# A change to a kernel

A Trainium2 kernel in raw Bass. Each change is traced through the code before it is run; then its result is given, and at the end why.

## The inputs

The reference program's inputs, by name, type and shape:

~~~text
L0_attn_x: float32 [1, 2048, 128]
L0_attn_Wq: float32 [128, 1024]
L0_attn_bq: float32 [1024]
L0_attn_Wk: float32 [128, 1024]
L0_attn_bk: float32 [1024]
L0_attn_Wv: float32 [128, 1024]
L0_attn_bv: float32 [1024]
L0_attn_Wo: float32 [1024, 128]
L0_attn_bo: float32 [128]
L0_ffn_gate_w: float32 [128, 8]
L0_ffn_w1: float32 [8, 128, 512]
L0_ffn_b1: float32 [8, 512]
L0_ffn_w2: float32 [8, 512, 128]
L0_ffn_b2: float32 [8, 128]
~~~

## The kernel

This version passes the check below. Parts that the changes do not touch are left out, as marked.

~~~python
import math
from contextlib import ExitStack
import numpy as np
import concourse.bass as bass
from concourse import mybir
ALU = mybir.AluOpType
ACT = mybir.ActivationFunctionType
F32 = mybir.dt.float32
F32R = mybir.dt.float32r
U32 = mybir.dt.uint32
P = 128
T, D = 2048, 128
H, DH = 16, 64
HD = H * DH
E, F = 8, 512
EPS = 1e-5
DEN_MIN = 1e-6
NC = T // P
SC = 4
NS = NC // SC
ST = SC * P
NP = H // 2
VW = DH + 1
CS = 2 * VW
GH = 4
NG = H // GH
FB = F // P
EJ = 2
QK_JOBS = 2 * NP
KN_JOBS = 2 * SC
BIG_JOBS = QK_JOBS + KN_JOBS
V_JOBS = 2 * SC
GROUPS = SC * NG
YT_AT, TANH_AT = 11, 2
STEPS = EJ * NS
def moe_block(nc, x, Wq, bq, Wk, bk, Wv, bv, Wo, bo, gate_w, w1, b1, w2, b2,
              c_rot, c_mask, c_ident, c_iota, out):
    with ExitStack() as ctx:
        def sb(name, shape, dt=F32):
            return ctx.enter_context(nc.sbuf_tensor(name, shape, dt))
        def sem(name):
            return ctx.enter_context(nc.semaphore(name))
        ps = ctx.enter_context(nc.psum_tensor("ps", [P, 8, 512], F32))
        x_sb = sb("x_sb", [P, NC, D])
        w_hi = [sb(f"w_hi{k}", [P, HD], F32R) for k in range(3)]
        w_lo = [sb(f"w_lo{k}", [P, HD], F32R) for k in range(3)]
        wo_sb = sb("wo_sb", [P, NP, D])
        gate_sb = sb("gate_sb", [P, E])
        gate_hi = sb("gate_hi", [P, E], F32R)
        gate_lo = sb("gate_lo", [P, E], F32R)
        brows = sb("brows", [2 * NP + E * FB, P])
        bcols = sb("bcols", [P, 2 * NP + E * FB])
        bv_all = sb("bv_all", [P, HD])
        bo_all = sb("bo_all", [P, D])
        b2_sb = sb("b2_sb", [E, D])
        rot = sb("rot", [P, 2, NC])
        mask = sb("mask", [P, 2 * P])
        ident = sb("ident", [P, P])
        iota = sb("iota", [P, E])
        neg_half = sb("neg_half", [P, NC])
        mv = sb("mv", [P, NC, 2])
        st6 = sb("st6", [P, NC, 6])
        rstd = sb("rstd", [P, NC])
        veps = sb("veps", [P, NC])
        xh = sb("xh", [P, SC, D])
        xT_hi = sb("xT_hi", [P, ST], F32R)
        xT_lo = sb("xT_lo", [P, ST], F32R)
        qT = sb("qT", [P, NP, ST])
        kT = sb("kT", [P, NP, ST])
        kn = sb("kn", [P, SC, HD])
        w_in = [kn[:, k, :] for k in range(3)]
        vb = sb("vb", [P, 2, HD // 2])
        vcs = sb("vcs", [P, SC, H, 2, VW])
        cs4 = sb("cs4", [P, 2, SC])
# ... lines 75 to 97 left out
        gap = sb("gap", [P, SC])
        th = sb("th", [P, SC])
# ... lines 100 to 117 left out
        bT_ok = sem("bT_ok")
        whi_ok = sem("whi_ok")
        wlo_ok = sem("wlo_ok")
        var1 = sem("var1")
        rstd1_ok = sem("rstd1_ok")
# ... lines 123 to 133 left out
        xh_ok = sem("xh_ok")
        xT_ps = sem("xT_ps")
        xThi_ok = sem("xThi_ok")
        xTlo_ok = sem("xTlo_ok")
        big_ps = sem("big_ps")
        big_ok = sem("big_ok")
        v_ps = sem("v_ps")
        v_add = sem("v_add")
        v_cos = sem("v_cos")
        v_sin = sem("v_sin")
        cs_ok = sem("cs_ok")
        vone = sem("vone")
        sc_ps = sem("sc_ps")
        am_ok = sem("am_ok")
        o_ps = sem("o_ps")
        tc_ok = sem("tc_ok")
# ... lines 150 to 152 left out
        on_ok = sem("on_ok")
# ... lines 154 to 165 left out
        gap_ok = sem("gap_ok")
        th_ok = sem("th_ok")
# ... lines 168 to 185 left out
        def _(sp):
            xv = x.rearrange("a (c p) d -> p (a c) d", p=P)
            sp.dma_start(x_sb[:, 0:SC, :], xv[:, 0:SC, :]).then_inc(x_in[0], 16)
            sp.dma_start(w_in[1], Wk).then_inc(wl_in[1], 16)
            sp.dma_start(w_in[0], Wq).then_inc(wl_in[0], 16)
            sp.dma_start(w_in[2], Wv).then_inc(wl_in[2], 16)
            for k in range(1, NS):
                sp.dma_start(x_sb[:, k * SC:(k + 1) * SC, :], xv[:, k * SC:(k + 1) * SC, :]).then_inc(x_in[k], 16)
            sp.dma_start(wo_sb[:], Wo.rearrange("(b p) n -> p b n", p=P)).then_inc(c_in, 16)
            for j in range(EJ):
                sp.dma_start(w1_in[:, j, :], w1[j]).then_inc(w1_load[j], 16)
                sp.dma_start(w2_sb[:, j, :, :], w2[j].rearrange("(b p) d -> p b d", p=P)).then_inc(w2_load[j], 16)
            with sp.Fori(1, E // EJ) as i:
                for j in range(EJ):
                    sp.wait_ge(w1hi_ok, i * EJ + (j + 1 - EJ))
                    sp.wait_ge(w1lo_ok, i * EJ + (j + 1 - EJ))
                    sp.dma_start(w1_in[:, j, :], w1[bass.ds(i * EJ + j, 1), :, :].rearrange("e d f -> d (e f)")
                                 ).then_inc(w1_load[j], 16)
                    sp.wait_ge(y_ps, i * STEPS + (j + 1 - EJ) * NS)
                    sp.dma_start(w2_sb[:, j, :, :], w2[bass.ds(i * EJ + j, 1), :, :].rearrange("e (b p) d -> p (e b) d", p=P)
                                 ).then_inc(w2_load[j], 16)
            ov = out.rearrange("a (c p) d -> p (a c) d", p=P)
            for k in range(NS):
                sp.wait_ge(y_ok, E * NS - NS + k + 1)
                sp.dma_start(ov[:, k * SC:(k + 1) * SC, :], acc[:, k * SC:(k + 1) * SC, :]).then_inc(stored, 16)
            sp.wait_ge(stored, 16 * NS)
        @block.gpsimd
        def _(pool):
            pool.memset(neg_half[:], -0.5).then_inc(memsets, 1)
            pool.memset(state[:], 0.0).then_inc(memsets, 1)
            pool.wait_ge(memsets, 2)
            for k in range(NS):
                pool.wait_ge(var1, k + 1)
                pool.tensor_tensor(rstd[:, k * SC:(k + 1) * SC], veps[:, k * SC:(k + 1) * SC],
                                   neg_half[:, 0:SC], ALU.pow).then_inc(rstd1_ok, 1)
            def normalise(i, c):
                pool.wait_ge(rden_ok, i * SC + c + 1)
                if c >= 2:
                    pool.wait_ge(oT_ps, i * 2 * SC + 2 * (c - 1))
                pool.tensor_tensor(on[:, c % 2, :, :], tcs[:, c % 2, :, 0:DH],
                                   rden[:, c % 2, :, None].broadcast_to([P, H, DH]), ALU.mult
                                   ).then_inc(on_ok, 1)
            def tail(i):
                pool.wait_ge(var2, i + 1)
                pool.tensor_tensor(rstd2[:], veps2[:], neg_half[:, 0:SC], ALU.pow).then_inc(rstd2_ok, 1)
                pool.wait_ge(yThi_ok, i + 1)
                pool.tensor_copy(yTall[:, 0, bass.ds(i * ST, ST)], f32(yT_hi[:])).then_inc(yT_all, 1)
                pool.wait_ge(yTlo_ok, i + 1)
                pool.tensor_copy(yTall[:, 1, bass.ds(i * ST, ST)], f32(yT_lo[:])).then_inc(yT_all, 1)
            for c in range(SC):
                normalise(0, c)
            with pool.Fori(1, NS) as i:
                tail(i - 1)
                for c in range(SC):
                    if c < 2:
                        pool.wait_ge(oT_ps, (i - 1) * 2 * SC + 2 * (c + SC - 1))
                    normalise(i, c)
            tail(NS - 1)
        @block.scalar
        def _(act):
            act.dma_start(brows[0:NP, :], bq.rearrange("(r p) -> r p", p=P)).then_inc(brow_in, 16)
            act.dma_start(brows[NP:2 * NP, :], bk.rearrange("(r p) -> r p", p=P)).then_inc(brow_in, 16)
            act.dma_start(brows[2 * NP:, :], b1.rearrange("e (b p) -> (e b) p", p=P)).then_inc(brow_in, 16)
            act.dma_start(ident[:], c_ident).then_inc(brow_in, 16)
            act.dma_start(rot[:], c_rot.rearrange("p (a c) -> p a c", a=2)).then_inc(c_in, 16)
            act.dma_start(mask[:], c_mask).then_inc(c_in, 16)
# ... lines 252 to 257 left out
            act.activation(warm[:], neg_half[:, 0:1], ACT.Gelu)
            for k in (1, 0, 2):
                act.wait_ge(wl_in[k], 16)
                act.activation(w_hi[k][:], w_in[k], ACT.Copy).then_inc(whi_ok, 1)
                if k == 1:
                    act.wait_ge(bT_ps, 1)
                    act.activation(bcols[:], ps[:, 6, 0:2 * NP + E * FB], ACT.Copy).then_inc(bT_ok, 1)
                    act.wait_ge(xT_ps, 1)
                    act.activation(xT_hi[:], ps[:, 4, :], ACT.Copy).then_inc(xThi_ok, 1)
            act.wait_ge(c_in, 16 * 8)
            act.activation(gate_hi[:], gate_sb[:], ACT.Copy).then_inc(whi_ok, 1)
            act.wait_ge(bT_ok, 1)
            def turn_out(i, c):
                for half in range(2):
                    act.wait_ge(oT_ps, i * 2 * SC + 2 * c + half + 1)
                    act.activation(oT[:, c % 2, half * 4:half * 4 + 4, :],
                                   ps[:, 6 + half, :].rearrange("p (a b) -> p a b", b=P), ACT.Copy
                                   ).then_inc(oT_ok, 1)
            def front(i, tail):
                for j in range(QK_JOBS):
                    act.wait_ge(big_ps, i * BIG_JOBS + j + 1)
                    dst = (kT if j < NP else qT)[:, j % NP, :]
                    col = (NP if j < NP else 0) + j % NP
                    act.activation(dst, ps[:, j % 4, :], ACT.Relu, bias=bcols[:, col:col + 1]).then_inc(big_ok, 1)
                    if tail and j == YT_AT:
                        act.wait_ge(yT_ps, i)
                        act.activation(yT_hi[:], ps[:, 6, :], ACT.Copy).then_inc(yThi_ok, 1)
                for m in range(KN_JOBS):
                    act.wait_ge(big_ps, i * BIG_JOBS + QK_JOBS + m + 1)
                    act.activation(kn[:, m // 2, (m % 2) * 512:(m % 2) * 512 + 512], ps[:, (QK_JOBS + m) % 4, :],
                                   ACT.Copy).then_inc(big_ok, 1)
                    act.wait_ge(v_add, i * V_JOBS + m + 1)
                    if m == 0:
                        act.wait_ge(cs_ok, i + 1)
                    act.activation(vcs[:, m // 2, (m % 2) * 8:(m % 2) * 8 + 8, 0, 0:DH],
                                   vb[:, m % 2, :].rearrange("p (h d) -> p h d", d=DH), ACT.Copy,
                                   scale=cs4[:, 0, m // 2:m // 2 + 1]).then_inc(v_cos, 1)
                    if tail and m == TANH_AT:
                        act.wait_ge(gap_ok, i)
                        act.activation(th[:], gap[:], ACT.Tanh, scale=0.5).then_inc(th_ok, 1)
            def comb_turned(i):
                act.wait_ge(cT_ps, i + 1)
                act.activation(combT[:], ps[0:E, 7, :].rearrange("p (a b) -> p a b", b=P), ACT.Copy).then_inc(cT_ok, 1)
            def attention(i, tail):
                for n in range(GROUPS):
                    c, g = n // NG, n % NG
                    act.wait_ge(o_ps, i * GROUPS + n + 1)
                    if n >= 2:
                        act.wait_ge(tcs_ok, i * GROUPS + n - 1)
                    act.activation(tc[:, n % 2, :, :, :],
                                   ps[:, 2 + 2 * (n % 2):4 + 2 * (n % 2), 0:2 * CS]
                                   .rearrange("p a (b s v) -> p a b s v", b=2, s=2)[:, :, :, 0, :],
                                   ACT.Copy, scale=cs4[:, 0, c:c + 1]).then_inc(tc_ok, 1)
                    if tail and n == 0:
                        comb_turned(i - 1)
                    if g == 2 and c >= 1:
                        turn_out(i, c - 1)
            front(0, False)
            attention(0, False)
            with act.Fori(1, NS) as i:
                turn_out(i - 1, SC - 1)
                act.wait_ge(xT_ps, i + 1)
                act.activation(xT_hi[:], ps[:, 4, :], ACT.Copy).then_inc(xThi_ok, 1)
                front(i, True)
                attention(i, True)
            turn_out(NS - 1, SC - 1)
            act.wait_ge(yT_ps, NS)
            act.activation(yT_hi[:], ps[:, 6, :], ACT.Copy).then_inc(yThi_ok, 1)
            act.wait_ge(gap_ok, NS)
            act.activation(th[:], gap[:], ACT.Tanh, scale=0.5).then_inc(th_ok, 1)
            comb_turned(NS - 1)
            with act.Fori(0, E // EJ) as i:
                act.activation(b1_now[:], bcols[:, bass.ds(i * EJ * FB + 2 * NP, EJ * FB)], ACT.Copy).then_inc(b1_ok, 1)
                act.wait_ge(b1_ok, i + 1)
                for j in range(EJ):
                    act.wait_ge(w1_load[j], i * 16 + 16)
                    act.activation(w1_hi[:, j, :], w1_in[:, j, :], ACT.Copy).then_inc(w1hi_ok, 1)
                for n in range(STEPS):
                    j = n // NS
                    if n >= 2:
                        act.wait_ge(y_ps, i * STEPS + n - 1)
                    for b in range(FB):
                        act.wait_ge(h_ps, (i * STEPS + n) * FB + b + 1)
                        bank = (n * FB + b) % 4
                        act.activation(hT[:, n % 2, b, :], ps[:, bank, :], ACT.Gelu,
                                       bias=b1_now[:, j * FB + b:j * FB + b + 1]).then_inc(h_ok, 1)
                act.wait_ge(h_ok, i * STEPS * FB + STEPS * FB)
        @block.vector
        def _(dve):
            def norm1_stats(k):
                dve.wait_ge(x_in[k], 16)
                for c in range(k * SC, (k + 1) * SC):
                    last = dve.bn_stats(st6[:, c, :], x_sb[:, c, :])
                last.then_inc(bn1_ok, 1)
                dve.wait_ge(bn1_ok, k + 1)
                for c in range(k * SC, (k + 1) * SC):
                    last = dve.bn_aggr(mv[:, c, :], st6[:, c, :])
                last.then_inc(mv1_ok, 1)
                dve.wait_ge(mv1_ok, k + 1)
                dve.tensor_scalar(veps[:, k * SC:(k + 1) * SC], mv[:, k * SC:(k + 1) * SC, 1], EPS, None, ALU.add
                                  ).then_inc(var1, 1)
            def normed(i):
                for c in range(SC):
                    dve.tensor_scalar(xh[:, c, :], x_sb[:, bass.ds(i * SC + c, 1), :].rearrange("p a d -> p (a d)"),
                                      mv[:, bass.ds(i * SC + c, 1), 0], rstd[:, bass.ds(i * SC + c, 1)],
                                      ALU.subtract, ALU.mult).then_inc(xh_ok, 1)
            def low_half(k, count):
                dve.wait_ge(whi_ok, count)
                dve.tensor_tensor(w_lo[k][:], w_in[k], f32(w_hi[k][:]), ALU.subtract).then_inc(wlo_ok, 1)
            def angles(i):
                dve.tensor_copy(cs4[:], rot[:, :, bass.ds(i * SC, SC)]).then_inc(cs_ok, 1)
            def x_low(i):
                dve.wait_ge(xThi_ok, i + 1)
                dve.tensor_tensor(xT_lo[:], ps[:, 4, :], f32(xT_hi[:]), ALU.subtract).then_inc(xTlo_ok, 1)
            def ones_columns(i):
                dve.wait_ge(cs_ok, i + 1)
                for c in range(SC):
                    for s in range(2):
                        last = dve.tensor_copy(vcs[:, c, :, s, DH], cs4[:, s, c:c + 1].broadcast_to([P, H]))
                last.then_inc(vone, 1)
            def values(i, m):
                dve.wait_ge(v_ps, i * V_JOBS + m + 1)
                if m >= 2:
                    dve.wait_ge(v_cos, i * V_JOBS + m - 1)
                    dve.wait_ge(v_sin, i * V_JOBS + m - 1)
                dve.tensor_tensor(vb[:, m % 2, :], ps[:, 4 + m % 2, :], bv_all[:, (m % 2) * 512:(m % 2) * 512 + 512],
                                  ALU.add).then_inc(v_add, 1)
                dve.wait_ge(v_add, i * V_JOBS + m + 1)
                dve.tensor_scalar(vcs[:, m // 2, (m % 2) * 8:(m % 2) * 8 + 8, 1, 0:DH],
                                  vb[:, m % 2, :].rearrange("p (h d) -> p h d", d=DH),
                                  cs4[:, 1, m // 2:m // 2 + 1], None, ALU.mult).then_inc(v_sin, 1)
            def masked(i, n):
                dve.wait_ge(sc_ps, i * GROUPS + n + 1)
                if n >= 2:
                    dve.wait_ge(o_ps, i * GROUPS + n - 1)
                dve.tensor_tensor(am[:, n % 2, :, :], ps[:, 0:2, 0:2 * P],
                                  mask[:, None, :].broadcast_to([P, 2, 2 * P]), ALU.mult).then_inc(am_ok, 1)
            def taken(i, n):
                c, g = n // NG, n % NG
                ob = ps[:, 2 + 2 * (n % 2):4 + 2 * (n % 2), :]
                if g == 0 and c >= 2:
                    dve.wait_ge(on_ok, i * SC + c - 1)
                dve.wait_ge(tc_ok, i * GROUPS + n + 1)
                dve.tensor_tensor(state[:, 2 * g:2 * g + 2, :], ob[:, :, 2 * CS:3 * CS],
                                  state[:, 2 * g:2 * g + 2, :], ALU.add).then_inc(st_ok, 1)
                for r in range(2):
                    last = dve.scalar_tensor_tensor(
                        out=tcs[:, c % 2, g * GH + r:(g + 1) * GH:2, :],
                        in0=ob[:, r, 0:2 * CS].rearrange("p (b s v) -> p b s v", b=2, s=2)[:, :, 1, :],
                        scalar=cs4[:, 1, c:c + 1], in1=tc[:, n % 2, r, :, :],
                        op0=ALU.mult, op1=ALU.add)
                last.then_inc(tcs_ok, 1)
                if g == NG - 1:
                    dve.wait_ge(tcs_ok, i * GROUPS + n + 1)
                    dve.tensor_scalar(dmax[:, c % 2, :], tcs[:, c % 2, :, DH], DEN_MIN, None, ALU.max
                                      ).then_inc(dmax_ok, 1)
                    dve.wait_ge(dmax_ok, i * SC + c + 1)
                    dve.reciprocal(rden[:, c % 2, :], dmax[:, c % 2, :]).then_inc(rden_ok, 1)
            def residual(i, c):
                dve.wait_ge(wo_ps, i * SC + c + 1)
                dve.tensor_tensor(x2[:, c, :], ps[:, 7, 0:D], x2[:, c, :], ALU.add).then_inc(x2_ok, 1)
            def norm2(i):
                residual(i, SC - 1)
                dve.wait_ge(x2_ok, i * SC + SC)
                dve.memset(holder[:], 0.0)
                for c in range(SC):
                    last = dve.bn_stats(st62[:, c, :], x2[:, c, :])
                last.then_inc(bn2_ok, 1)
                dve.wait_ge(bn2_ok, i + 1)
                dve.memset(holder[:], 0.0)
                for c in range(SC):
                    last = dve.bn_aggr(mv2[:, c, :], st62[:, c, :])
                last.then_inc(mv2_ok, 1)
                dve.wait_ge(mv2_ok, i + 1)
                dve.tensor_scalar(veps2[:], mv2[:, :, 1], EPS, None, ALU.add).then_inc(var2, 1)
            def normed2(i):
                dve.wait_ge(rstd2_ok, i + 1)
                for c in range(SC):
                    last = dve.tensor_scalar(yh[:, c, :], x2[:, c, :], mv2[:, c, 0:1], rstd2[:, c:c + 1],
                                             ALU.subtract, ALU.mult)
                last.then_inc(yh_ok, 1)
            def y_low(i):
                dve.wait_ge(yThi_ok, i + 1)
                dve.tensor_tensor(yT_lo[:], ps[:, 6, :], f32(yT_hi[:]), ALU.subtract).then_inc(yTlo_ok, 1)
            def best_two(i):
                dve.wait_ge(lg_ps, i + 1)
                dve.tensor_copy(lg[:], ps[:, 7, 0:SC * E].rearrange("p (c e) -> p c e", e=E)).then_inc(lg_ok, 1)
                dve.wait_ge(lg_ok, i + 1)
                dve.memset(holder[:], 0.0)
                for c in range(SC):
                    last = dve.max(top[:, c, :], lg[:, c, :])
                last.then_inc(top_ok, 1)
                dve.wait_ge(top_ok, i + 1)
                dve.tensor_tensor(gap[:], top[:, :, 0], top[:, :, 1], ALU.subtract).then_inc(gap_ok, 1)
                for c in range(SC):
                    last = dve.max_index(idx[:, c, :], top[:, c, :], lg[:, c, :])
                last.then_inc(idx_ok, 1)
                dve.wait_ge(idx_ok, i + 1)
                dve.tensor_copy(idxf[:], idx[:, :, 0:2])
            def combine(i):
                dve.wait_ge(th_ok, i + 1)
                dve.tensor_scalar(wts[:, 0, :], th[:], 0.5, 0.5, ALU.mult, ALU.add)
                dve.tensor_scalar(wts[:, 1, :], th[:], -0.5, 0.5, ALU.mult, ALU.add).then_inc(wts_ok, 1)
                dve.wait_ge(wts_ok, i + 1)
                for c in range(SC):
                    dve.tensor_scalar(hot[:, c, :], iota[:], idxf[:, c, 1:2], wts[:, 1, c:c + 1],
                                      ALU.is_equal, ALU.mult)
                    last = dve.tensor_scalar(comb[:, c, :], iota[:], idxf[:, c, 0:1], wts[:, 0, c:c + 1],
                                             ALU.is_equal, ALU.mult)
                last.then_inc(hot_ok, 1)
                dve.wait_ge(hot_ok, i + 1)
                dve.tensor_tensor(comb[:], comb[:], hot[:], ALU.add).then_inc(comb_ok, 1)
                dve.wait_ge(comb_ok, i + 1)
                dve.tensor_copy(comb_all[:, bass.ds(i * SC, SC), :], comb[:])
            def open_sum(i):
                dve.wait_ge(b2_ps, i + 1)
                dve.tensor_tensor(acc[:, bass.ds(i * SC, SC), :], ps[:, 6, :].rearrange("p (c d) -> p c d", d=D),
                                  x2[:], ALU.add).then_inc(acc0_ok, 1)
            def open_residual(i):
                dve.tensor_tensor(x2[:], x_sb[:, bass.ds(i * SC, SC), :],
                                  bo_all[:, None, :].broadcast_to([P, SC, D]), ALU.add).then_inc(x2_open, 1)
            def attention(i, tail):
                for n in range(GROUPS + 1):
                    if n < GROUPS:
                        masked(i, n)
                    if n == 1:
                        if tail:
                            open_sum(i - 1)
                            dve.wait_ge(acc0_ok, i)
                        open_residual(i)
                        if not tail:
                            for k in range(1, NS):
                                norm1_stats(k)
                    if n >= 1:
                        taken(i, n - 1)
                    if n % NG == 3 and n >= NG:
                        if n // NG == 1:
                            dve.wait_ge(x2_open, i + 1)
                        residual(i, n // NG - 1)
            norm1_stats(0)
            low_half(1, 1)
            dve.wait_ge(rstd1_ok, 1)
            normed(0)
            low_half(0, 2)
            x_low(0)
            low_half(2, 3)
            dve.wait_ge(whi_ok, 4)
            dve.tensor_tensor(gate_lo[:], gate_sb[:], f32(gate_hi[:]), ALU.subtract).then_inc(wlo_ok, 1)
            angles(0)
            ones_columns(0)
            for m in range(V_JOBS):
                values(0, m)
            dve.wait_ge(memsets, 2)
            attention(0, False)
            dve.wait_ge(rstd1_ok, NS)
            with dve.Fori(1, NS) as i:
                normed(i)
                angles(i)
                x_low(i)
                norm2(i - 1)
                ones_columns(i)
                normed2(i - 1)
                y_low(i - 1)
                values(i, 0)
                values(i, 1)
                best_two(i - 1)
                values(i, 2)
                values(i, 3)
                combine(i - 1)
                for m in range(4, V_JOBS):
                    values(i, m)
                attention(i, True)
            norm2(NS - 1)
            normed2(NS - 1)
            y_low(NS - 1)
            best_two(NS - 1)
            combine(NS - 1)
            open_sum(NS - 1)
            dve.wait_ge(acc0_ok, NS)
# ... lines 537 to 552 left out
        def _(pe):
            mm = pe.matmul
            def split3(o, a, b, part_a, part_b):
                mm(o, part_a(a[0]), part_b(b[0]), start=True, stop=False)
                mm(o, part_a(a[0]), part_b(b[1]), start=False, stop=False)
                return mm(o, part_a(a[1]), part_b(b[0]), start=False, stop=True)
            def turn_x(i):
                for c in range(SC):
                    pe.wait_ge(xh_ok, i * SC + c + 1)
                    last = pe.transpose(ps[:, 4, c * P:(c + 1) * P], xh[:, c, :], ident[:])
                last.then_inc(xT_ps, 1)
            def front(i, tail):
                pe.wait_ge(xThi_ok, i + 1)
                pe.wait_ge(xTlo_ok, i + 1)
                for j in range(QK_JOBS):
                    w = 1 if j < NP else 0
                    if not tail and j == 0:
                        pe.wait_ge(bT_ok, 1)
                    if not tail and j % NP == 0:
                        pe.wait_ge(whi_ok, 1 + j // NP)
                        pe.wait_ge(wlo_ok, 1 + j // NP)
                    if j >= 4:
                        pe.wait_ge(big_ok, i * BIG_JOBS + j - 3)
                    b = j % NP
                    split3(ps[:, j % 4, :], (w_hi[w], w_lo[w]), (xT_hi, xT_lo),
                           lambda t: t[:, b * P:(b + 1) * P], lambda t: t[:]).then_inc(big_ps, 1)
                    if tail and j == 2:
                        project(i - 1, SC - 1)
                    if tail and j == YT_AT:
                        turn_y(i - 1)
                if tail:
                    gate(i - 1)
                else:
                    pe.wait_ge(whi_ok, 4)
                    pe.wait_ge(wlo_ok, 4)
                for m in range(V_JOBS):
                    c, half = m // 2, m % 2
                    if m >= 2:
                        pe.wait_ge(v_add, i * V_JOBS + m - 1)
                    split3(ps[:, 4 + m % 2, :], (xT_hi, xT_lo), (w_hi[2], w_lo[2]),
                           lambda t: t[:, c * P:(c + 1) * P], lambda t: t[:, half * 512:half * 512 + 512]
                           ).then_inc(v_ps, 1)
                    j = QK_JOBS + m
                    pe.wait_ge(big_ok, i * BIG_JOBS + j - 3)
                    for q in range(4):
                        last = pe.transpose(ps[:, j % 4, q * P:(q + 1) * P],
                                            kT[:, half * 4 + q, c * P:(c + 1) * P], ident[:])
                    last.then_inc(big_ps, 1)
                    if tail and m == V_JOBS - 1:
                        turn_comb(i - 1)
                pe.wait_ge(big_ok, i * BIG_JOBS + BIG_JOBS)
                pe.wait_ge(v_add, i * V_JOBS + V_JOBS)
            def scores(i, n):
                if n == 0:
                    pe.wait_ge(c_in, 16 * 8)
                c, g = n // NG, n % NG
                if n >= 1:
                    pe.wait_ge(am_ok, i * GROUPS + n)
                for h in range(g * GH, (g + 1) * GH):
                    r = slice(64 * (h % 2), 64 * (h % 2) + 64)
                    col = (h % GH) // 2 * P
                    last = mm(ps[:, h % 2, col:col + P], kT[r, h // 2, c * P:(c + 1) * P],
                              qT[r, h // 2, c * P:(c + 1) * P], start=True, stop=True)
                last.then_inc(sc_ps, 1)
            def outputs(i, n):
                c, g = n // NG, n % NG
                pe.wait_ge(am_ok, i * GROUPS + n + 1)
                if n >= 2:
                    pe.wait_ge(tcs_ok, i * GROUPS + n - 1)
                    pe.wait_ge(st_ok, i * GROUPS + n - 1)
                if c >= 1:
                    pe.wait_ge(st_ok, i * GROUPS + n - NG + 1)
                if g == 0:
                    pe.wait_ge(v_cos, i * V_JOBS + 2 * c + 2)
                    pe.wait_ge(v_sin, i * V_JOBS + 2 * c + 2)
                    pe.wait_ge(vone, i + 1)
                vh = lambda h: vcs[:, c, h, :, :].rearrange("p s v -> p (s v)")
                for h in range(g * GH, (g + 1) * GH):
                    q, r = h % GH // 2, h % 2
                    mm(ps[:, 2 + 2 * (n % 2) + r, q * CS:(q + 1) * CS], am[:, n % 2, r, q * P:(q + 1) * P],
                       vh(h), start=(q == 0), stop=False, skip_group_check=True)
                for h in range(g * GH, (g + 1) * GH):
                    q, r = h % GH // 2, h % 2
                    rows = slice(64 * r, 64 * r + 64)
                    mm(ps[:, 2 + 2 * (n % 2) + r, q * CS:(q + 1) * CS], qT[rows, h // 2, c * P:(c + 1) * P],
                       state[rows, h // 2, :], start=False, stop=True, skip_group_check=True)
                for h in range(g * GH, (g + 1) * GH):
                    q, r = h % GH // 2, h % 2
                    last = mm(ps[64 * r:64 * r + 64, 2 + 2 * (n % 2) + q, 2 * CS:3 * CS],
                              kn[:, c, h * DH:(h + 1) * DH], vh(h), start=True, stop=True, skip_group_check=True)
                last.then_inc(o_ps, 1)
            def turn_out(i, c):
                pe.wait_ge(on_ok, i * SC + c + 1)
                for half in range(2):
                    if half == 1 and c >= 1:
                        pe.wait_ge(x2_ok, i * SC + c)
                    for q in range(4):
                        pr = half * 4 + q
                        last = pe.transpose(ps[:, 6 + half, q * P:(q + 1) * P],
                                            on[:, c % 2, 2 * pr:2 * pr + 2, :].rearrange("p h d -> p (h d)"),
                                            ident[:])
                    last.then_inc(oT_ps, 1)
            def project(i, c):
                pe.wait_ge(oT_ok, i * 2 * SC + 2 * c + 2)
                for pr in range(NP):
                    last = mm(ps[:, 7, 0:D], oT[:, c % 2, pr, :], wo_sb[:, pr, :], start=(pr == 0), stop=(pr == NP - 1))
                last.then_inc(wo_ps, 1)
            def turn_y(i):
                pe.wait_ge(yh_ok, i + 1)
                for c in range(SC):
                    last = pe.transpose(ps[:, 6, c * P:(c + 1) * P], yh[:, c, :], ident[:])
                last.then_inc(yT_ps, 1)
            def gate(i):
                pe.wait_ge(yThi_ok, i + 1)
                pe.wait_ge(yTlo_ok, i + 1)
                for c in range(SC):
                    last = split3(ps[:, 7, c * E:(c + 1) * E], (yT_hi, yT_lo), (gate_hi, gate_lo),
                                  lambda t: t[:, c * P:(c + 1) * P], lambda t: t[:])
                last.then_inc(lg_ps, 1)
            def turn_comb(i):
                pe.wait_ge(comb_ok, i + 1)
                for c in range(SC):
                    last = pe.transpose(ps[0:E, 7, c * P:(c + 1) * P], comb[:, c, :], ident[:])
                last.then_inc(cT_ps, 1)
            def biases(i):
                pe.wait_ge(cT_ok, i + 1)
                for c in range(SC):
                    last = mm(ps[:, 6, c * D:(c + 1) * D], combT[:, c, :], b2_sb[:], start=True, stop=True)
                last.then_inc(b2_ps, 1)
            def attention(i, tail):
                for n in range(GROUPS + 1):
                    if n < GROUPS:
                        scores(i, n)
                    if n >= 1:
                        outputs(i, n - 1)
                    if tail and n == 1:
                        biases(i - 1)
                    if n % NG == 2 and n >= NG:
                        if n // NG == 1 and tail:
                            pe.wait_ge(acc0_ok, i)
                        turn_out(i, n // NG - 1)
                    if n % NG == 3 and n >= NG:
                        project(i, n // NG - 1)
            pe.wait_ge(brow_in, 16 * 4)
            pe.transpose(ps[:, 6, 0:2 * NP + E * FB], brows[:], ident[0:2 * NP + E * FB, 0:2 * NP + E * FB]
                         ).then_inc(bT_ps, 1)
            turn_x(0)
            front(0, False)
            attention(0, False)
            with pe.Fori(1, NS) as i:
                turn_x(i)
                turn_out(i - 1, SC - 1)
                front(i, True)
                attention(i, True)
            turn_out(NS - 1, SC - 1)
            project(NS - 1, SC - 1)
            turn_y(NS - 1)
            gate(NS - 1)
            turn_comb(NS - 1)
            biases(NS - 1)
            pe.wait_ge(acc0_ok, NS)
            pe.wait_ge(yT_all, 2 * NS)
            with pe.Fori(0, E // EJ) as i:
                def hidden(n):
                    j, s = n // NS, n % NS
                    if s == 0:
                        pe.wait_ge(w1lo_ok, i * EJ + j + 1)
                        pe.wait_ge(w1hi_ok, i * EJ + j + 1)
                    for b in range(FB):
                        k = n * FB + b
                        if k >= 4:
                            pe.wait_ge(h_ok, i * STEPS * FB + k - 3)
                        split3(ps[:, k % 4, :], (w1_hi, w1_lo), (0, 1),
                               lambda t: t[:, j, b * P:(b + 1) * P], lambda t: yTall[:, t, s * ST:(s + 1) * ST]
                               ).then_inc(h_ps, 1)
                def down(n):
                    j = n // NS
                    pe.wait_ge(h_ok, (i * STEPS + n + 1) * FB)
                    if n % NS == 0:
                        pe.wait_ge(w2_load[j], i * 16 + 16)
# ... lines 733 to 745 left out
_INS = ["L0_attn_x", "L0_attn_Wq", "L0_attn_bq", "L0_attn_Wk", "L0_attn_bk", "L0_attn_Wv", "L0_attn_bv",
        "L0_attn_Wo", "L0_attn_bo", "L0_ffn_gate_w", "L0_ffn_w1", "L0_ffn_b1", "L0_ffn_w2", "L0_ffn_b2"]
def shape_constants():
    angles = np.float32(math.pi / (2.0 * T)) * np.arange(T, dtype=np.float32)
    rot = np.stack([np.cos(angles), np.sin(angles)]).astype(np.float32)
    rot = np.ascontiguousarray(rot.reshape(2, NC, P).transpose(2, 0, 1).reshape(P, 2 * NC))
    mask = np.tile(np.triu(np.ones((P, P), np.float32)), (1, 2))
    iota = np.tile(np.arange(E, dtype=np.float32), (P, 1))
    return {"c_rot": rot, "c_mask": mask, "c_ident": np.eye(P, dtype=np.float32), "c_iota": iota}
def kernel(**inputs):
    import concourse.bacc as bacc
    from concourse.bass_utils import run_bass_kernel_spmd
    nc = bacc.Bacc("TRN2", target_bir_lowering=False, num_devices=1)
    arrays = {f"in_{name}": np.ascontiguousarray(inputs[name]) for name in _INS}
    arrays.update(shape_constants())
    args = [nc.dram_tensor(n, a.shape, mybir.dt.from_np(a.dtype), kind="ExternalInput").ap()
            for n, a in arrays.items()]
    out = nc.dram_tensor("out", (1, T, D), F32, kind="ExternalOutput").ap()
    moe_block(nc, *args, out)
    r = run_bass_kernel_spmd(nc, [arrays], core_ids=[0])
    return r.results[0]["out"]
~~~

## The check

Each version is built for the chip and then run in the instruction-level simulator with its race detector on. The run must end, and the outputs must be finite and agree with the reference within bounds. A version can fail by a data race, a semaphore race, a deadlock, NaN or inf, wrong values, a read of memory that it has not written, or a refusal by the build. The simulator fills memory that was never written with NaN and refuses most reads of bytes that still belong to an earlier tile.

## Change 1, to the kernel above

~~~diff
--- before.py
+++ after.py
@@ -31,7 +31,19 @@
 BIG_JOBS = QK_JOBS + KN_JOBS
 V_JOBS = 2 * SC
 GROUPS = SC * NG
-YT_AT, TANH_AT = 11, 2
+FRONT = []
+for _j in range(QK_JOBS):
+    FRONT.append(("qk", _j))
+    if _j % 2:
+        FRONT.append(("v", _j // 2))
+    if _j >= NP + 1:
+        FRONT.append(("kn", _j - NP - 1))
+FRONT.append(("kn", KN_JOBS - 1))
+KT_DONE = NP
+OT_AT, WO_AT, YT_AT, GATE_AT = ("qk", 2), ("qk", 4), ("qk", 11), ("qk", 14)
+NORM_AFTER, YLOW_AFTER, BEST_AFTER = 2, 5, 7
+def j_of(k):
+    return sum(kind != "v" for kind, _ in FRONT[:k + 1])
 STEPS = EJ * NS
 def moe_block(nc, x, Wq, bq, Wk, bk, Wv, bv, Wo, bo, gate_w, w1, b1, w2, b2,
               c_rot, c_mask, c_ident, c_iota, out):
@@ -41,7 +53,7 @@
         def sem(name):
             return ctx.enter_context(nc.semaphore(name))
         ps = ctx.enter_context(nc.psum_tensor("ps", [P, 8, 512], F32))
-        x_sb = sb("x_sb", [P, NC, D])
+        x_sb = sb("x_sb", [P, NC + SC, D])
         w_hi = [sb(f"w_hi{k}", [P, HD], F32R) for k in range(3)]
         w_lo = [sb(f"w_lo{k}", [P, HD], F32R) for k in range(3)]
         wo_sb = sb("wo_sb", [P, NP, D])
@@ -58,9 +70,9 @@
         ident = sb("ident", [P, P])
         iota = sb("iota", [P, E])
         neg_half = sb("neg_half", [P, NC])
-        mv = sb("mv", [P, NC, 2])
+        mv = sb("mv", [P, NC + SC, 2])
         st6 = sb("st6", [P, NC, 6])
-        rstd = sb("rstd", [P, NC])
+        rstd = sb("rstd", [P, NC + SC])
         veps = sb("veps", [P, NC])
         xh = sb("xh", [P, SC, D])
         xT_hi = sb("xT_hi", [P, ST], F32R)
@@ -139,8 +151,7 @@
         big_ok = sem("big_ok")
         v_ps = sem("v_ps")
         v_add = sem("v_add")
-        v_cos = sem("v_cos")
-        v_sin = sem("v_sin")
+        v_rot = sem("v_rot")
         cs_ok = sem("cs_ok")
         vone = sem("vone")
         sc_ps = sem("sc_ps")
@@ -213,7 +224,10 @@
         def _(pool):
             pool.memset(neg_half[:], -0.5).then_inc(memsets, 1)
             pool.memset(state[:], 0.0).then_inc(memsets, 1)
-            pool.wait_ge(memsets, 2)
+            pool.memset(x_sb[:, NC:, :], 0.0).then_inc(memsets, 1)
+            pool.memset(mv[:, NC:, :], 0.0).then_inc(memsets, 1)
+            pool.memset(rstd[:, NC:], 0.0).then_inc(memsets, 1)
+            pool.wait_ge(memsets, 5)
             for k in range(NS):
                 pool.wait_ge(var1, k + 1)
                 pool.tensor_tensor(rstd[:, k * SC:(k + 1) * SC], veps[:, k * SC:(k + 1) * SC],
@@ -261,9 +275,9 @@
                 act.activation(w_hi[k][:], w_in[k], ACT.Copy).then_inc(whi_ok, 1)
                 if k == 1:
                     act.wait_ge(bT_ps, 1)
-                    act.activation(bcols[:], ps[:, 6, 0:2 * NP + E * FB], ACT.Copy).then_inc(bT_ok, 1)
+                    act.activation(bcols[:], ps[:, 7, 0:2 * NP + E * FB], ACT.Copy).then_inc(bT_ok, 1)
                     act.wait_ge(xT_ps, 1)
-                    act.activation(xT_hi[:], ps[:, 4, :], ACT.Copy).then_inc(xThi_ok, 1)
+                    act.activation(xT_hi[:], ps[:, 6, :], ACT.Copy).then_inc(xThi_ok, 1)
             act.wait_ge(c_in, 16 * 8)
             act.activation(gate_hi[:], gate_sb[:], ACT.Copy).then_inc(whi_ok, 1)
             act.wait_ge(bT_ok, 1)
@@ -274,27 +288,25 @@
                                    ps[:, 6 + half, :].rearrange("p (a b) -> p a b", b=P), ACT.Copy
                                    ).then_inc(oT_ok, 1)
             def front(i, tail):
-                for j in range(QK_JOBS):
-                    act.wait_ge(big_ps, i * BIG_JOBS + j + 1)
-                    dst = (kT if j < NP else qT)[:, j % NP, :]
-                    col = (NP if j < NP else 0) + j % NP
-                    act.activation(dst, ps[:, j % 4, :], ACT.Relu, bias=bcols[:, col:col + 1]).then_inc(big_ok, 1)
-                    if tail and j == YT_AT:
+                for k, (kind, j) in enumerate(FRONT):
+                    if kind == "qk":
+                        dst = (kT if j < NP else qT)[:, j % NP, :]
+                        col = (NP if j < NP else 0) + j % NP
+                        act.wait_ge(big_ps, i * BIG_JOBS + j_of(k))
+                        act.activation(dst, ps[:, (j_of(k) - 1) % 4, :], ACT.Relu, bias=bcols[:, col:col + 1]
+                                       ).then_inc(big_ok, 1)
+                    if kind == "kn":
+                        act.wait_ge(big_ps, i * BIG_JOBS + j_of(k))
+                        act.activation(kn[:, j // 2, (j % 2) * 512:(j % 2) * 512 + 512], ps[:, (j_of(k) - 1) % 4, :],
+                                       ACT.Copy).then_inc(big_ok, 1)
+                    if tail and (kind, j) == OT_AT:
+                        turn_out(i - 1, SC - 1)
+                    if tail and (kind, j) == YT_AT:
                         act.wait_ge(yT_ps, i)
                         act.activation(yT_hi[:], ps[:, 6, :], ACT.Copy).then_inc(yThi_ok, 1)
-                for m in range(KN_JOBS):
-                    act.wait_ge(big_ps, i * BIG_JOBS + QK_JOBS + m + 1)
-                    act.activation(kn[:, m // 2, (m % 2) * 512:(m % 2) * 512 + 512], ps[:, (QK_JOBS + m) % 4, :],
-                                   ACT.Copy).then_inc(big_ok, 1)
-                    act.wait_ge(v_add, i * V_JOBS + m + 1)
-                    if m == 0:
-                        act.wait_ge(cs_ok, i + 1)
-                    act.activation(vcs[:, m // 2, (m % 2) * 8:(m % 2) * 8 + 8, 0, 0:DH],
-                                   vb[:, m % 2, :].rearrange("p (h d) -> p h d", d=DH), ACT.Copy,
-                                   scale=cs4[:, 0, m // 2:m // 2 + 1]).then_inc(v_cos, 1)
-                    if tail and m == TANH_AT:
-                        act.wait_ge(gap_ok, i)
-                        act.activation(th[:], gap[:], ACT.Tanh, scale=0.5).then_inc(th_ok, 1)
+            def x_turned(i):
+                act.wait_ge(xT_ps, i + 1)
+                act.activation(xT_hi[:], ps[:, 6, :], ACT.Copy).then_inc(xThi_ok, 1)
             def comb_turned(i):
                 act.wait_ge(cT_ps, i + 1)
                 act.activation(combT[:], ps[0:E, 7, :].rearrange("p (a b) -> p a b", b=P), ACT.Copy).then_inc(cT_ok, 1)
@@ -309,15 +321,17 @@
                                    .rearrange("p a (b s v) -> p a b s v", b=2, s=2)[:, :, :, 0, :],
                                    ACT.Copy, scale=cs4[:, 0, c:c + 1]).then_inc(tc_ok, 1)
                     if tail and n == 0:
+                        act.wait_ge(gap_ok, i)
+                        act.activation(th[:], gap[:], ACT.Tanh, scale=0.5).then_inc(th_ok, 1)
+                    if tail and n == 2:
                         comb_turned(i - 1)
                     if g == 2 and c >= 1:
                         turn_out(i, c - 1)
+                    if n == GROUPS - 1:
+                        x_turned(i + 1)
             front(0, False)
             attention(0, False)
             with act.Fori(1, NS) as i:
-                turn_out(i - 1, SC - 1)
-                act.wait_ge(xT_ps, i + 1)
-                act.activation(xT_hi[:], ps[:, 4, :], ACT.Copy).then_inc(xThi_ok, 1)
                 front(i, True)
                 attention(i, True)
             turn_out(NS - 1, SC - 1)
@@ -368,7 +382,7 @@
                 dve.tensor_copy(cs4[:], rot[:, :, bass.ds(i * SC, SC)]).then_inc(cs_ok, 1)
             def x_low(i):
                 dve.wait_ge(xThi_ok, i + 1)
-                dve.tensor_tensor(xT_lo[:], ps[:, 4, :], f32(xT_hi[:]), ALU.subtract).then_inc(xTlo_ok, 1)
+                dve.tensor_tensor(xT_lo[:], ps[:, 6, :], f32(xT_hi[:]), ALU.subtract).then_inc(xTlo_ok, 1)
             def ones_columns(i):
                 dve.wait_ge(cs_ok, i + 1)
                 for c in range(SC):
@@ -378,14 +392,15 @@
             def values(i, m):
                 dve.wait_ge(v_ps, i * V_JOBS + m + 1)
                 if m >= 2:
-                    dve.wait_ge(v_cos, i * V_JOBS + m - 1)
-                    dve.wait_ge(v_sin, i * V_JOBS + m - 1)
+                    dve.wait_ge(v_rot, i * V_JOBS + m - 1)
                 dve.tensor_tensor(vb[:, m % 2, :], ps[:, 4 + m % 2, :], bv_all[:, (m % 2) * 512:(m % 2) * 512 + 512],
                                   ALU.add).then_inc(v_add, 1)
                 dve.wait_ge(v_add, i * V_JOBS + m + 1)
-                dve.tensor_scalar(vcs[:, m // 2, (m % 2) * 8:(m % 2) * 8 + 8, 1, 0:DH],
-                                  vb[:, m % 2, :].rearrange("p (h d) -> p h d", d=DH),
-                                  cs4[:, 1, m // 2:m // 2 + 1], None, ALU.mult).then_inc(v_sin, 1)
+                for s in range(2):
+                    last = dve.tensor_scalar(vcs[:, m // 2, (m % 2) * 8:(m % 2) * 8 + 8, s, 0:DH],
+                                             vb[:, m % 2, :].rearrange("p (h d) -> p h d", d=DH),
+                                             cs4[:, s, m // 2:m // 2 + 1], None, ALU.mult)
+                last.then_inc(v_rot, 1)
             def masked(i, n):
                 dve.wait_ge(sc_ps, i * GROUPS + n + 1)
                 if n >= 2:
@@ -480,7 +495,9 @@
                 for n in range(GROUPS + 1):
                     if n < GROUPS:
                         masked(i, n)
-                    if n == 1:
+                    if tail and n == 2:
+                        combine(i - 1)
+                    if n == 5:
                         if tail:
                             open_sum(i - 1)
                             dve.wait_ge(acc0_ok, i)
@@ -490,6 +507,10 @@
                                 norm1_stats(k)
                     if n >= 1:
                         taken(i, n - 1)
+                    if n == 2 * NG + 1:
+                        if not tail:
+                            dve.wait_ge(rstd1_ok, NS)
+                        normed(i + 1)
                     if n % NG == 3 and n >= NG:
                         if n // NG == 1:
                             dve.wait_ge(x2_open, i + 1)
@@ -507,26 +528,23 @@
             ones_columns(0)
             for m in range(V_JOBS):
                 values(0, m)
-            dve.wait_ge(memsets, 2)
+            dve.wait_ge(memsets, 5)
             attention(0, False)
-            dve.wait_ge(rstd1_ok, NS)
+            x_low(1)
             with dve.Fori(1, NS) as i:
-                normed(i)
                 angles(i)
-                x_low(i)
-                norm2(i - 1)
                 ones_columns(i)
-                normed2(i - 1)
-                y_low(i - 1)
-                values(i, 0)
-                values(i, 1)
-                best_two(i - 1)
-                values(i, 2)
-                values(i, 3)
-                combine(i - 1)
-                for m in range(4, V_JOBS):
+                for m in range(V_JOBS):
                     values(i, m)
+                    if m == NORM_AFTER:
+                        norm2(i - 1)
+                        normed2(i - 1)
+                    if m == YLOW_AFTER:
+                        y_low(i - 1)
+                    if m == BEST_AFTER:
+                        best_two(i - 1)
                 attention(i, True)
+                x_low(i + 1)
             norm2(NS - 1)
             normed2(NS - 1)
             y_low(NS - 1)
@@ -559,47 +577,50 @@
             def turn_x(i):
                 for c in range(SC):
                     pe.wait_ge(xh_ok, i * SC + c + 1)
-                    last = pe.transpose(ps[:, 4, c * P:(c + 1) * P], xh[:, c, :], ident[:])
+                    last = pe.transpose(ps[:, 6, c * P:(c + 1) * P], xh[:, c, :], ident[:])
                 last.then_inc(xT_ps, 1)
             def front(i, tail):
                 pe.wait_ge(xThi_ok, i + 1)
                 pe.wait_ge(xTlo_ok, i + 1)
-                for j in range(QK_JOBS):
-                    w = 1 if j < NP else 0
-                    if not tail and j == 0:
-                        pe.wait_ge(bT_ok, 1)
-                    if not tail and j % NP == 0:
-                        pe.wait_ge(whi_ok, 1 + j // NP)
-                        pe.wait_ge(wlo_ok, 1 + j // NP)
-                    if j >= 4:
-                        pe.wait_ge(big_ok, i * BIG_JOBS + j - 3)
-                    b = j % NP
-                    split3(ps[:, j % 4, :], (w_hi[w], w_lo[w]), (xT_hi, xT_lo),
-                           lambda t: t[:, b * P:(b + 1) * P], lambda t: t[:]).then_inc(big_ps, 1)
-                    if tail and j == 2:
+                for k, (kind, j) in enumerate(FRONT):
+                    if kind == "v":
+                        if not tail and j == 0:
+                            pe.wait_ge(whi_ok, 4)
+                            pe.wait_ge(wlo_ok, 4)
+                        if j >= 2:
+                            pe.wait_ge(v_add, i * V_JOBS + j - 1)
+                        c, half = j // 2, j % 2
+                        split3(ps[:, 4 + j % 2, :], (xT_hi, xT_lo), (w_hi[2], w_lo[2]),
+                               lambda t: t[:, c * P:(c + 1) * P], lambda t: t[:, half * 512:half * 512 + 512]
+                               ).then_inc(v_ps, 1)
+                        continue
+                    if j_of(k) > 4:
+                        pe.wait_ge(big_ok, i * BIG_JOBS + j_of(k) - 4)
+                    bank = ps[:, (j_of(k) - 1) % 4, :]
+                    if kind == "qk":
+                        if not tail and j == 0:
+                            pe.wait_ge(bT_ok, 1)
+                        if not tail and j % NP == 0:
+                            pe.wait_ge(whi_ok, 1 + j // NP)
+                            pe.wait_ge(wlo_ok, 1 + j // NP)
+                        w, b = 1 if j < NP else 0, j % NP
+                        split3(bank, (w_hi[w], w_lo[w]), (xT_hi, xT_lo),
+                               lambda t: t[:, b * P:(b + 1) * P], lambda t: t[:]).then_inc(big_ps, 1)
+                    else:
+                        if j == 0:
+                            pe.wait_ge(big_ok, i * BIG_JOBS + KT_DONE)
+                        for q in range(4):
+                            last = pe.transpose(bank[:, q * P:(q + 1) * P],
+                                                kT[:, (j % 2) * 4 + q, j // 2 * P:(j // 2 + 1) * P], ident[:])
+                        last.then_inc(big_ps, 1)
+                    if tail and (kind, j) == OT_AT:
+                        turn_out(i - 1, SC - 1)
+                    if tail and (kind, j) == WO_AT:
                         project(i - 1, SC - 1)
-                    if tail and j == YT_AT:
+                    if tail and (kind, j) == YT_AT:
                         turn_y(i - 1)
-                if tail:
-                    gate(i - 1)
-                else:
-                    pe.wait_ge(whi_ok, 4)
-                    pe.wait_ge(wlo_ok, 4)
-                for m in range(V_JOBS):
-                    c, half = m // 2, m % 2
-                    if m >= 2:
-                        pe.wait_ge(v_add, i * V_JOBS + m - 1)
-                    split3(ps[:, 4 + m % 2, :], (xT_hi, xT_lo), (w_hi[2], w_lo[2]),
-                           lambda t: t[:, c * P:(c + 1) * P], lambda t: t[:, half * 512:half * 512 + 512]
-                           ).then_inc(v_ps, 1)
-                    j = QK_JOBS + m
-                    pe.wait_ge(big_ok, i * BIG_JOBS + j - 3)
-                    for q in range(4):
-                        last = pe.transpose(ps[:, j % 4, q * P:(q + 1) * P],
-                                            kT[:, half * 4 + q, c * P:(c + 1) * P], ident[:])
-                    last.then_inc(big_ps, 1)
-                    if tail and m == V_JOBS - 1:
-                        turn_comb(i - 1)
+                    if tail and (kind, j) == GATE_AT:
+                        gate(i - 1)
                 pe.wait_ge(big_ok, i * BIG_JOBS + BIG_JOBS)
                 pe.wait_ge(v_add, i * V_JOBS + V_JOBS)
             def scores(i, n):
@@ -623,8 +644,7 @@
                 if c >= 1:
                     pe.wait_ge(st_ok, i * GROUPS + n - NG + 1)
                 if g == 0:
-                    pe.wait_ge(v_cos, i * V_JOBS + 2 * c + 2)
-                    pe.wait_ge(v_sin, i * V_JOBS + 2 * c + 2)
+                    pe.wait_ge(v_rot, i * V_JOBS + 2 * c + 2)
                     pe.wait_ge(vone, i + 1)
                 vh = lambda h: vcs[:, c, h, :, :].rearrange("p s v -> p (s v)")
                 for h in range(g * GH, (g + 1) * GH):
@@ -685,7 +705,9 @@
                         scores(i, n)
                     if n >= 1:
                         outputs(i, n - 1)
-                    if tail and n == 1:
+                    if tail and n == 3:
+                        turn_comb(i - 1)
+                    if tail and n == 4:
                         biases(i - 1)
                     if n % NG == 2 and n >= NG:
                         if n // NG == 1 and tail:
@@ -693,17 +715,19 @@
                         turn_out(i, n // NG - 1)
                     if n % NG == 3 and n >= NG:
                         project(i, n // NG - 1)
+                    if n == GROUPS - 1:
+                        turn_x(i + 1)
             pe.wait_ge(brow_in, 16 * 4)
-            pe.transpose(ps[:, 6, 0:2 * NP + E * FB], brows[:], ident[0:2 * NP + E * FB, 0:2 * NP + E * FB]
+            pe.transpose(ps[:, 7, 0:2 * NP + E * FB], brows[:], ident[0:2 * NP + E * FB, 0:2 * NP + E * FB]
                          ).then_inc(bT_ps, 1)
             turn_x(0)
             front(0, False)
             attention(0, False)
             with pe.Fori(1, NS) as i:
-                turn_x(i)
-                turn_out(i - 1, SC - 1)
                 front(i, True)
                 attention(i, True)
+            pe.wait_ge(xThi_ok, NS + 1)
+            pe.wait_ge(xTlo_ok, NS + 1)
             turn_out(NS - 1, SC - 1)
             project(NS - 1, SC - 1)
             turn_y(NS - 1)
~~~

### Trace

1. The hunks in order:
- Constants: `FRONT` list, `j_of`, `KT_DONE`, new placement keys; `TANH_AT` goes.
- `x_sb`, `mv` and `rstd` grow by SC chunks.
- `v_cos`/`v_sin` become `v_rot`.
- Pool: three more memsets, `memsets` now 5.
- ACT: bias turn reads bank 7, x turn reads bank 6; `front` follows `FRONT`; V scaling leaves ACT; tanh, `comb_turned` and `x_turned` sit in attention.
- DVE: `x_low` reads bank 6; `values` writes both vcs halves; `combine` at n=2, `open_sum` and `open_residual` at n=5, `normed(i+1)` at n=9; `x_low(i+1)` ends each trip.
- PE: `turn_x` goes to bank 6 at n=15, V and kn jobs are mixed into QK, `turn_comb` at n=3, `biases` at n=4; two waits follow the loop.

2. `FRONT` by hand: qk0, qk1, v0, qk2, qk3, v1 … qk9, v4, kn0, qk10, kn1, qk11, v5, kn2 … qk15, v7, kn6, kn7. That is 16 qk, 8 v and 8 kn, so 24 non-v jobs = `BIG_JOBS`. PE and ACT both use bank `(j_of(k) - 1) % 4` in one order. qk4 has j_of 5 and waits `big_ok` for 1, the reader of the same bank. kn0 has j_of 11, bank 2, waits for 7 and then for `KT_DONE` = 8; the first eight non-v jobs are exactly kT. kn7 waits for 20. The closing wait for 24 covers qT and kn.

3. Does kn get overwritten too early in trip 0, since `w_in` is kn? kn0 is now at job 11. PE waits `whi_ok` 4 and `wlo_ok` 4 before v0, ahead of kn0, and ACT writes kn only after that job's `big_ps`. Every ACT and DVE read of `w_in` precedes those counts. In later trips kn is read by `outputs(i-1, 15)`, earlier on PE; the skill's TensorE page states that matmuls start and complete in program order. The waits for 4 need only start-up work: `x_low(0)` needs `xT_ps` 1, which PE issues before `front(0)`. No cycle.

4. V banks 4 and 5: who drained attention (i-1)? Its n=15 used banks 4 and 5. `front(i)` waits `xTlo_ok` i+1, and `x_low(i)` follows `taken(i-1, 15)` on DVE, which waited `tc_ok`. The skill's PSUM page calls the VectorE and ScalarE queues strict FIFO. Within a trip v2 waits `v_add` 1 and v7 waits 6. Closed by `pe.wait_ge(xTlo_ok, i + 1)`.

5. vcs and cs4. `angles(i)` and `ones_columns(i)` now start the trip. `turn_x` comes before `outputs(15)` on PE, so `xThi_ok` alone would not cover PE's vcs reads. DVE's `taken(i-1, 15)` does: `tc_ok` 16 follows ACT's wait on `o_ps` 16, so all vcs reads and ACT's cs4 reads are over. ACT's wait on `cs_ok` was removed; does its tc scale read cs4 early? The chain is `cs_ok` waited in `ones_columns`, then `v_rot`, PE's `pe.wait_ge(v_rot, i * V_JOBS + 2 * c + 2)`, `o_ps`, ACT. Ordered.
`v_rot` counts once per m, on the second write. For m=2 the wait is 1, after m=0's reads of vb; `v_add` still precedes the two reads. c=3 waits for 8, the trip's total. The operands are the old SBUF sine form with index s, legal on VectorE.

6. x turn. `normed(i+1)` at n=9 overwrites xh; `turn_x(i)` was on PE before `front(i)`, and `masked(i, 9)` waited a later `sc_ps`. At i=0, `norm1_stats(1..3)` run at n=5, before the wait `rstd1_ok` NS at n=9. Pool handles all rstd before `normalise(0, 0)`, and PE needs `on_ok` 1 only at n=6, after `scores(5)` and `outputs(4)`. DVE n=5 can proceed, so no cycle.
At PE n=15, bank 6 last held `turn_out(i, 2)` from n=14. `project(i, 2)`, just before `turn_x`, waits `oT_ok` i*8+6, after ACT's copies. The new bank is read by ACT after tc 15 and then by DVE; `front(i+1)` waits both before `OT_AT` rewrites bank 6. xT_hi's old PE reads precede `xT_ps`.

7. The last trip: `normed(4)` touches chunks 16 to 19 of x_sb (size 20), also mv and rstd. Those are the memset zones, and `dve.wait_ge(memsets, 5)` precedes. Zero times zero is finite. `xThi_ok` is 1 at start plus 4 from attention = 5; `xTlo_ok` is `x_low(0)`, `x_low(1)` and 2 to 4 = 5. Both match `NS + 1`, before the final `turn_out` writes bank 6. ACT's waits on memsets are in lines left out, partly; neg_half remains the first memset. Growth is 2 KiB plus 48 bytes; the total cannot be formed.

8. Bank 7 and bank 6 in `front(i)`. Bias columns: bank 7 is read before `bT_ok`, waited at qk0. After qk2, `turn_out(i-1, 3)` waits `x2_ok` for three residuals on its bank 7 half. `project` after qk4 waits `oT_ok`. `norm2` after m=2 needs v2 (after qk5) and `wo_ps`, both reached. `turn_y` after qk11 needs `yh_ok`; DVE is past m=2 with Pool's `rstd2_ok`, and Pool stands in `tail(i-1)`. v5 comes after `turn_y` and needs `v_add` 4, from m=3, which needs nothing of `turn_y`. `y_low` after m=5 feeds gate after qk14. `best_two` after m=7 needs `lg_ps`, issued before v7. No cycle. Gate's bank 7 was read by the residual inside `norm2`, before `yTlo_ok`.

9. Attention, middle trip. Does `combine` at DVE n=2 stall PE? It needs `th_ok`, which ACT posts after tc 0; that needs `o_ps` 1, from PE n=1. PE n=3 runs `scores(3)` on masked 2, already issued before `combine`, then `outputs(2)`, then `turn_comb`. ACT after tc 2 needs `o_ps` 3, posted ahead of `turn_comb`. `biases` at PE n=4 needs `cT_ok`, then `open_sum` at DVE n=5 reads bank 6. PE's `turn_out(i, 0)` at n=6 waits `acc0_ok`. Bank 7's lg was copied before `comb_ok`; combT's copy precedes `biases`. x2 is replaced after `open_sum`, and the first residual comes at n=7 behind `x2_open`.

10. Slots on and tcs: `norm2(i-1)` waited `wo_ps` of c=3, hence every `on_ok`, before `taken(i, 0)` rewrites tcs. Pool's c=1 waits `oT_ps` of `turn_out(i-1, 3)`, now after qk2, which needs no later Pool work. idxf stands further from its reader than in the drain code. These close.

11. Weighing: no fault was met. The riskiest new access is `turn_x(i+1)` writing bank 6 at n=15 while attention still runs; `project`'s `pe.wait_ge(oT_ok, i * 2 * SC + 2 * c + 2)` closes it before and the two xT waits in `front` after. The forecast is a pass, with some doubt left for the hidden declarations.

Verdict before the run: it passes the check (chance of passing: 88 in 100).

### Result

The version passed the check.

## Why change 1 passed

A near version failed with a data race:

~~~text
PsumBankConflict: PSUM bank conflict (core 0): PE WRITE(ps) and the earlier Activation READ(ps) both use PSUM bank 6, partitions 0-31, and nothing orders them: the earlier instruction is Activation instruction #221 and engine PE is only synchronized with Activation instructions through #220.
Prior Instruction I-575 : ACT Activation wait:S[xT_ps]>=R[Activation_tmp_572] out=[dt.float32r@xT_hi_set:[[512, 128], [1, 512]]] in=[dt.float32@ps_set+3072:[[4096, 128], [1, 512]], 0, 1, 0] func=ActivationFunctionType.Copy  update:S[xThi_ok]++1
[cut]
~~~

From that version to this one:

~~~diff
--- before.py
+++ after.py
@@ -727,4 +727,6 @@
                 front(i, True)
                 attention(i, True)
+            pe.wait_ge(xThi_ok, NS + 1)
+            pe.wait_ge(xTlo_ok, NS + 1)
             turn_out(NS - 1, SC - 1)
             project(NS - 1, SC - 1)
~~~

The easiest place to break is the end of the slab loop. The change makes `attention` issue `turn_x(i + 1)` at n = 15 in every trip, the last included, so a fifth x turn lands in bank 6. ACT reads it in `x_turned(NS)` and DVE in `x_low(NS)`. Inside the loop the next `front` waits `xThi_ok` and `xTlo_ok` before `turn_out` reuses bank 6. After the last trip no `front` follows, and `turn_out(NS - 1, SC - 1)` writes bank 6 having waited only `on_ok`. The lines `pe.wait_ge(xThi_ok, NS + 1)` and `pe.wait_ge(xTlo_ok, NS + 1)` order it: 1 + 4 = 5 increments each.

The near version differs by exactly these two lines. Its message names the ACT copy into `xT_hi`, input offset 3072 = 6 × 512, which is bank 6, waiting `xT_ps`. PE knew ACT only through #220, one short of that copy; #220 is likely the n = 15 `tc` copy, known through `tc_ok`, `rden_ok` and `on_ok`. The PE write is not named; likely it is the first transpose of that `turn_out`.

The rule comes from the message and the Trainium skill's PSUM page: accesses of two engines to one bank and quadrant must be ordered. The page gives `PSUM_COLLISION` for such a pair when the two run at once; the near version was not run on a chip.

The trace in hindsight. Step 7 decided it: it counted both semaphores to 5 and placed the waits before the final `turn_out`.

Step 5 is false in "`xThi_ok` alone would not cover PE's vcs reads": `x_turned` stands behind tc 15 on ACT, whose `act.wait_ge(o_ps, ...)` for n = 15 already covers `outputs(15)`. Its conclusion stands.

Step 11's "the two xT waits in `front` after" misses the last trip, where the post-loop waits do this.

Step 7's remark on ACT's memset waits rests on lines left out. The pass settles that doubt and the hidden declarations for the simulator.

To carry over. When a loop body is changed to prepare the next trip's data, check what the last trip leaves in flight: the wait at the head of the next trip is missing there, so the first later write to that PSUM bank must itself be ordered after every reader, for example by a wait that covers them.
